# A change to a kernel

A Trainium2 kernel in Tile for eight cores. Each change is traced through the code before it is run; then its result is given, and at the end why.

## The inputs

From the reference program:

~~~python
kernel_name = 'mk_xattn_ffn_d1_seqx_r2_7ba9de'
~~~

The reference program's inputs, by name, type and shape, before any split over the cores:

~~~text
x: bfloat16 [2, 2048, 512]
ctx_1024: bfloat16 [2, 128, 512]
L0_xattn_Wq: bfloat16 [512, 512]
L0_xattn_Wk: bfloat16 [512, 512]
L0_xattn_Wv: bfloat16 [512, 512]
L0_xattn_Wcq: bfloat16 [512, 512]
L0_xattn_Wck: bfloat16 [512, 512]
L0_xattn_Wcv: bfloat16 [512, 512]
L0_xattn_gamma: bfloat16 [512]
L0_xattn_beta: bfloat16 [512]
L0_xattn_W1: bfloat16 [512, 512]
L0_xattn_b1: bfloat16 [512]
L0_ffn_wg: bfloat16 [32, 512]
L0_ffn_w1: bfloat16 [32, 512, 512]
L0_ffn_w2: bfloat16 [32, 512, 512]
L0_ffn_w3: bfloat16 [32, 512, 512]
L0_ffn_sw1: bfloat16 [512, 512]
L0_ffn_sw2: bfloat16 [512, 512]
L0_ffn_sw3: bfloat16 [512, 512]
~~~

## The kernel

This version passes the check below. Parts that the changes do not touch are left out, as marked.

~~~python
import numpy as np
import ml_dtypes
from concourse import bass, mybir
BF = mybir.dt.bfloat16
F32 = mybir.dt.float32
I32 = mybir.dt.int32
U32 = mybir.dt.uint32
ALU = mybir.AluOpType
ACTF = mybir.ActivationFunctionType
AX = mybir.AxisListType
GROUPS = [list(range(8))]
CHIP = ("core_a", "core_b", "hbm")
CAP = 640
NTOK = 4096
SCALE = 1.0 / float(np.sqrt(512.0))
def input_shard_spec():
    return {
        "x": ("core_a", None, None),
        "ctx_1024": ("core_a", None, None),
        "L0_ffn_w1": (CHIP, None, None),
        "L0_ffn_w2": (CHIP, None, None),
        "L0_ffn_w3": (CHIP, None, None),
    }
def _consts():
    bf = ml_dtypes.bfloat16
    ident = np.eye(128, dtype=np.float32)
    U = np.triu(np.ones((128, 128), np.float32))
# ... lines 28 to 33 left out
    L = np.zeros((128, 128), np.float32)
# ... lines 35 to 53 left out
def kernel(tc, ins, outs):
# ... lines 55 to 57 left out
    W = {k[3:] if k.startswith("L0_") else k: v for k, v in ins.items()}
# ... lines 59 to 64 left out
    agd = nc.dram_tensor("agd", [NTOK, 512], BF)
    gatd = nc.dram_tensor("gatd", [NTOK, 512], BF)
    ypd = nc.dram_tensor("ypd", [NTOK + CAP, 512], BF)
    PS = tc.psum_pool(name="psum", bufs=1)
    pers = tc.sbuf_pool(name="pers", bufs=1)
    with pers as pp, PS as ps:
        def psS():
            return ps.tile([128, 512], F32, name="psS", tag="S", bufs=4)
        def psT():
            return ps.tile([128, 512], BF, name="psT", tag="T", bufs=2)
        def psO():
            return ps.tile([128, 512], F32, name="psO", tag="O", bufs=2)
        pid = nc.sync.partition_id()
        c = pid % 4
        ident = pp.tile([128, 128], BF, name="ident")
        nc.scalar.dma_start(out=ident[:], in_=ident_d[:, :])
        eps5 = pp.tile([128, 1], F32, name="eps5")
        eps3 = pp.tile([128, 1], F32, name="eps3")
# ... lines 83 to 85 left out
        xnT = pp.tile([128, 4, 512], BF, name="xnT")
        base = pp.tile([128, 4, 512], F32, name="base")
        wsend = pp.tile([128, 8, 4, 4], BF, name="wsend")
        wown = pp.tile([128, 8, 4, 4], BF, name="wown")
        ones = pp.tile([128, 128], BF, name="ones")
        nc.vector.memset(ones[:], 1.0)
        def loadw(name, pool, eng=nc.sync, tag=None, bufs=1):
            t = pool.tile([128, 4, 512], BF, name=name, tag=tag or name, bufs=bufs)
            eng.dma_start(out=t[:], in_=W[name].rearrange("(k p) h -> p k h", p=128))
            return t
        fr_cm = tc.sbuf_pool(name="front", bufs=1)
        at_cm = tc.sbuf_pool(name="attn", bufs=1, side="right")
        fp = fr_cm.__enter__()
        ap = at_cm.__enter__()
        xv = x[0].rearrange("(g i p) d -> i p g d", i=4, p=128)
        xk = [(fp if i == 0 else ap).tile([128, 4, 512], BF, name=f"xk{i}") for i in range(4)]
        def loadx(i):
            src = xv[bass.ds((c + i) % 4, 1)].rearrange("o p g d -> (o p) g d")
            nc.sync.dma_start(out=xk[i][:], in_=src)
        wk = loadw("xattn_Wk", ap, eng=nc.scalar, tag="raw", bufs=3)
        loadx(0)
        wq = loadw("xattn_Wq", ap, eng=nc.scalar)
        loadx(1)
        loadx(2)
        loadx(3)
        mask = ap.tile([128, 512], BF, name="mask")
        nc.sync.dma_start(out=mask[:], in_=mask_d[bass.ds(c, 1), :, :].rearrange("o p k -> (o p) k"))
        ctxs = ap.tile([128, 512], BF, name="ctxs")
        nc.sync.dma_start(out=ctxs[:], in_=W["ctx_1024"][0])
        wv = loadw("xattn_Wv", fp)
        wck = loadw("xattn_Wck", ap, tag="raw", bufs=3)
        wcq = loadw("xattn_Wcq", ap, tag="raw", bufs=3)
        gbc = fp.tile([128, 512], BF, name="gbc")
        bbc = fp.tile([128, 512], BF, name="bbc")
        gv, bv = W["xattn_gamma"], W["xattn_beta"]
        gT = fp.tile([128, 4], BF, name="gT")
        bT = fp.tile([128, 4], BF, name="bT")
        nc.sync.dma_start(out=gT[:], in_=gv.rearrange("(k p) -> p k", p=128), allow_slow_non_contiguous=True)
        nc.sync.dma_start(out=bT[:], in_=bv.rearrange("(k p) -> p k", p=128), allow_slow_non_contiguous=True)
        nc.sync.dma_start(out=gbc[:], in_=gv.rearrange("(o d) -> o d", o=1).to_broadcast([128, 512]))
        nc.sync.dma_start(out=bbc[:], in_=bv.rearrange("(o d) -> o d", o=1).to_broadcast([128, 512]))
        wcv = loadw("xattn_Wcv", ap, tag="raw", bufs=3)
        w1 = loadw("xattn_W1", ap, tag="raw", bufs=3)
        b1row = fp.tile([1, 512], BF, name="b1row")
        nc.sync.dma_start(out=b1row[:], in_=W["xattn_b1"].rearrange("(o d) -> o d", o=1))
        wgs = fp.tile([32, 512], BF, name="wgs")
        nc.sync.dma_start(out=wgs[:], in_=W["ffn_wg"][:, :])
        Um = pp.tile([128, 128], BF, name="Um")
        nc.sync.dma_start(out=Um[:], in_=U_d[:, :])
        Lm = pp.tile([128, 128], BF, name="Lm")
        nc.sync.dma_start(out=Lm[:], in_=L_d[:, :])
        slt = pp.tile([128, 20], F32, name="slt")
        nc.sync.dma_start(out=slt[:], in_=sl_d[:, :])
        zt = pp.tile([128, 512], BF, name="zt")
        nc.vector.memset(zt[:], 0.0)
        def load_expert(e, pool):
            res = []
            for nm in ("ffn_w1", "ffn_w3", "ffn_w2"):
                t = pool.tile([128, 4, 512], BF, name=f"{nm}_{e}")
                nc.sync.dma_start(out=t[:], in_=W[nm][e].rearrange("(k p) h -> p k h", p=128))
                res.append(t)
            return res
        def stats(pool, src, mv=None, tagp=""):
            st = pool.tile([128, 6], F32, name="st", tag="st", bufs=8)
            nc.vector.bn_stats(st[:], src)
            if mv is None:
                mv = pool.tile([128, 2], F32, name="mv", tag="mv", bufs=8)[:]
            nc.vector.bn_aggr(mv, st[:])
            return mv
        def rstd_of(pool, var, eps, n=1):
            lnv = pool.tile([128, n], F32, name=f"lnv{n}", tag=f"lnv{n}", bufs=8)
            nc.scalar.activation(lnv[:], var, ACTF.Ln, bias=eps)
            rs = pool.tile([128, n], F32, name=f"rs{n}", tag=f"rs{n}", bufs=8)
            nc.scalar.activation(rs[:], lnv[:], ACTF.Exp, scale=-0.5)
            return rs
        def nbias(pool, mean, rs, n=1):
            nbt = pool.tile([128, n], F32, name=f"nbt{n}", tag=f"nbt{n}", bufs=8)
            nc.vector.scalar_tensor_tensor(nbt[:], mean, -1.0, rs[:], ALU.mult, ALU.mult)
            return nbt
        def ln_act(pool, dst, src, mv, rs):
            nbt = nbias(pool, mv[:, 0:1], rs)
            nc.scalar.activation(dst, src, ACTF.Identity, bias=nbt[:], scale=rs[:])
        def ev_act(o, i):
            nc.scalar.copy(o, i)
        def ev_dve(o, i):
            nc.vector.tensor_copy(o, i)
        def transpose4(src, dstT, ev):
            pt = psT()
            for k in range(4):
                nc.tensor.transpose(pt[:, k * 128:(k + 1) * 128], src[:, k * 128:(k + 1) * 128], ident[:])
            ev(dstT, pt[:].rearrange("p (k s) -> p k s", k=4))
        def transpose_w(src, dst, ev):
            for dchunk in range(4):
                pt = psT()
                for k in range(4):
                    nc.tensor.transpose(pt[:, k * 128:(k + 1) * 128], src[:, k, dchunk * 128:(dchunk + 1) * 128], ident[:])
                ev(dst[:, dchunk, :], pt[:])
        h = [(fp if i == 0 else ap).tile([128, 4, 512], BF, name=f"h{i}") for i in range(4)]
        hT = ap.tile([128, 4, 2048], BF, name="hT")
        def ln0(i):
            mv = ap.tile([128, 4, 2], F32, name="mv4", tag="mv4", bufs=4)
            for g in range(4):
                stats(ap, xk[i][:, g, :], mv[:, g, :])
            rs = rstd_of(ap, mv[:, :, 1], eps5[:], 4)
            nbt = nbias(ap, mv[:, :, 0], rs, 4)
            for g in range(4):
                o, src = h[i][:, g, :], xk[i][:, g, :]
                if i == 2:
                    nc.scalar.activation(o, src, ACTF.Identity, bias=nbt[:, g:g + 1], scale=rs[:, g:g + 1])
                else:
                    eng = nc.gpsimd if i == 3 else nc.vector
                    eng.tensor_scalar(o, src, mv[:, g, 0:1], rs[:, g:g + 1], ALU.subtract, ALU.mult)
                col = g * 512 + i * 128
                transpose4(o, hT[:, :, col:col + 128], ev_dve if i == 2 else ev_act)
        wkT = ap.tile([128, 4, 512], BF, name="wkT", tag="wT")
        transpose_w(wk, wkT, ev_act)
        ln0(0)
        def hown(k):
            return hT[:, k, :].rearrange("p (g r) -> p g r", g=4)[:, :, 0:128]
        QT = ap.tile([128, 4, 512], BF, name="QT")
        for dd in range(4):
            po = psO()
            for k in range(4):
                nc.tensor.matmul(po[:], wq[:, k, dd * 128:(dd + 1) * 128], hown(k), start=(k == 0), stop=(k == 3))
            ev_act(QT[:, dd, :], po[:])
        ln0(1)
        QpT = ap.tile([128, 4, 512], BF, name="QpT")
        for f in range(4):
            po = psO()
            for k in range(4):
                nc.tensor.matmul(po[:], wkT[:, k, f * 128:(f + 1) * 128], QT[:, k, :], start=(k == 0), stop=(k == 3))
            nc.scalar.activation(QpT[:, f, :], po[:], ACTF.Copy, scale=SCALE)
        ln0(2)
        ln0(3)
        def prep():
            ctxT = ap.tile([128, 4, 128], BF, name="ctxT")
            transpose4(ctxs, ctxT[:], ev_dve)
            wcqT = ap.tile([128, 4, 512], BF, name="wcqT", tag="wT")
            transpose_w(wcq, wcqT, ev_act)
            KcT = ap.tile([128, 4, 128], BF, name="KcT")
            po = psO()
            for dd in range(4):
                for k in range(4):
                    nc.tensor.matmul(po[:, dd * 128:(dd + 1) * 128], wck[:, k, dd * 128:(dd + 1) * 128], ctxT[:, k, :], start=(k == 0), stop=(k == 3))
            ev_act(KcT[:].rearrange("p a b -> p (a b)"), po[:])
            Mr = ap.tile([128, 4, 128], BF, name="Mr")
            Mg = fp.tile([128, 4, 128], BF, name="Mg")
            po = psO()
            for ee in range(4):
                for k in range(4):
                    nc.tensor.matmul(po[:, ee * 128:(ee + 1) * 128], wcqT[:, k, ee * 128:(ee + 1) * 128], KcT[:, k, :], start=(k == 0), stop=(k == 3))
            nc.scalar.activation(Mr[:].rearrange("p a b -> p (a b)"), po[:], ACTF.Copy, scale=SCALE)
            for k in range(4):
                nc.gpsimd.tensor_scalar(Mg[:, k, :], Mr[:, k, :], gT[:, k:k + 1], None, ALU.mult)
            po = psO()
            for k in range(4):
                nc.tensor.matmul(po[0:1, 0:128], bT[:, k:k + 1], Mr[:, k, :], start=(k == 0), stop=(k == 3))
            bM = fp.tile([1, 128], BF, name="bM")
            nc.scalar.copy(bM[:], po[0:1, 0:128])
            Vc = fp.tile([128, 512], BF, name="Vc")
            po = psO()
            for k in range(4):
                nc.tensor.matmul(po[:], ctxT[:, k, :], wcv[:, k, :], start=(k == 0), stop=(k == 3))
            nc.vector.tensor_tensor(Vc[:], po[:], bbc[:], ALU.add)
            w1g = fp.tile([128, 4, 512], BF, name="w1g")
            for k in range(4):
                nc.gpsimd.tensor_scalar(w1g[:, k, :], w1[:, k, :], gT[:, k:k + 1], None, ALU.mult)
            po = psO()
            for k in range(4):
                nc.tensor.matmul(po[0:1, :], bT[:, k:k + 1], w1[:, k, :], start=(k == 0), stop=(k == 3))
            b1p = fp.tile([1, 512], BF, name="b1p")
            nc.vector.tensor_tensor(b1p[:], po[0:1, :], b1row[:], ALU.add)
            dg = fp.tile([128, 4, 128], BF, name="dg")
            for k in range(4):
                nc.gpsimd.tensor_scalar(dg[:, k, :], ident[:], gT[:, k:k + 1], None, ALU.mult)
            wgT = fp.tile([128, 4, 32], BF, name="wgT")
            pt = psT()
            for k in range(4):
                nc.tensor.transpose(pt[:, k * 32:(k + 1) * 32], wgs[:, k * 128:(k + 1) * 128], ident[0:32, 0:32])
            nc.vector.tensor_copy(wgT[:].rearrange("p a b -> p (a b)"), pt[:, 0:128])
            return Mg, bM, Vc, w1g, b1p, dg, wgT
        agv = agd.ap().rearrange("(r t p) f -> t p r f", t=4, p=128)
        def attend(j):
            ng = j + 1
            Ss = []
            mx = ap.tile([128, 4], F32, name="mx", tag="mx", bufs=4)
            for g in range(ng):
                S = psS()
                for k in range(4):
                    nc.tensor.matmul(S[:], QpT[:, k, j * 128:(j + 1) * 128], hT[:, k, g * 512:(g + 1) * 512], start=(k == 0), stop=(k == 3 and g < j))
                if g == j:
                    nc.tensor.matmul(S[:], ident[:], mask[:], start=False, stop=True)
                nc.vector.reduce_max(mx[:, g:g + 1], S[:], axis=AX.X, negate=True)
                Ss.append(S)
            if ng > 1:
                nb = ap.tile([128, 1], F32, name="nb", tag="nb", bufs=4)
                nc.vector.tensor_reduce(nb[:], mx[:, 0:ng], axis=AX.X, op=ALU.min)
                nb = nb[:]
            else:
                nb = mx[:, 0:1]
            P = ap.tile([128, 2048], BF, name="P", tag="P", bufs=2)
            ls = ap.tile([128, 4], F32, name="ls", tag="ls", bufs=4)
            PT = ap.tile([128, 16, 128], BF, name="PT", tag="PT", bufs=2)
            for g in range(ng):
                nc.scalar.activation(P[:, g * 512:(g + 1) * 512], Ss[g][:], ACTF.Exp, bias=nb, accum_out=ls[:, g:g + 1])
                transpose4(P[:, g * 512:(g + 1) * 512], PT[:, g * 4:(g + 1) * 4, :], ev_dve)
            if ng > 1:
                l = fp.tile([128, 1], F32, name="l", tag="l", bufs=4)
                nc.vector.reduce_sum(l[:], ls[:, 0:ng], axis=AX.X)
                l = l[:]
            else:
                l = ls[:, 0:1]
            epl = fp.tile([128, 1], F32, name="epl", tag="epl", bufs=4)
            nc.vector.scalar_tensor_tensor(epl[:], l, 1e-3, l, ALU.mult, ALU.mult)
            dl = fp.tile([128, 128], BF, name="dl", tag="dl", bufs=4)
            nc.vector.tensor_scalar(dl[:], ident[:], l, None, ALU.mult)
            po = psO()
            nk = 4 * ng
            for dd in range(4):
                for kt in range(nk):
                    g, i = kt // 4, kt % 4
                    nc.tensor.matmul(po[:, dd * 128:(dd + 1) * 128], h[i][:, g, dd * 128:(dd + 1) * 128], PT[:, kt, :], start=(kt == 0), stop=(kt == nk - 1))
            oT = fp.tile([128, 4, 128], BF, name="oT", tag="oT", bufs=4)
            ev_act(oT[:].rearrange("p a b -> p (a b)"), po[:])
            return oT, epl, dl
        att = {}
        cross = []
        def chain(j, cc):
            psC = psO if j < 2 else psS
            oT, epl, dl = att[j]
            Mg, bM, Vc, w1g, b1p, dg, wgT = cross
            po = psC()
            for k in range(4):
                nc.tensor.matmul(po[:], oT[:, k, :], wv[:, k, :], start=(k == 0), stop=False)
            nc.tensor.matmul(po[:], dl[:], h[0][:, j, :], start=False, stop=True)
            mv = stats(fp, po[:])
            rs = rstd_of(fp, mv[:, 1:2], epl[:])
            xh = fp.tile([128, 512], BF, name="xh", tag="xh", bufs=4)
            ln_act(fp, xh[:], po[:], mv, rs)
            xhT = fp.tile([128, 4, 128], BF, name="xhT", tag="xhT", bufs=4)
            transpose4(xh, xhT[:], ev_act)
            yield
            sc = psC()
            for k in range(4):
                nc.tensor.matmul(sc[:, 0:128], xhT[:, k, :], Mg[:, k, :], start=(k == 0), stop=False)
            nc.tensor.matmul(sc[:, 0:128], ones[0:1, :], bM[:], start=False, stop=True)
            nb2 = fp.tile([128, 1], F32, name="nb2", tag="nb2", bufs=4)
            nc.vector.reduce_max(nb2[:], sc[:, 0:128], axis=AX.X, negate=True)
            pc = fp.tile([128, 128], BF, name="pc", tag="pc", bufs=4)
            l2 = fp.tile([128, 1], F32, name="l2", tag="l2", bufs=4)
            nc.scalar.activation(pc[:], sc[:, 0:128], ACTF.Exp, bias=nb2[:], accum_out=l2[:])
            nc.vector.reciprocal(l2[:], l2[:])
            nc.vector.tensor_scalar(pc[:], pc[:], l2[:], None, ALU.mult)
            pt = psT()
            nc.tensor.transpose(pt[:, 0:128], pc[:], ident[:])
            pcT = fp.tile([128, 128], BF, name="pcT", tag="pcT", bufs=4)
            ev_dve(pcT[:], pt[:, 0:128])
            yield
            pa = psC()
            nc.tensor.matmul(pa[:], pcT[:], Vc[:], start=True, stop=False)
            for k in range(4):
                nc.tensor.matmul(pa[:, k * 128:(k + 1) * 128], xhT[:, k, :], dg[:, k, :], start=False, stop=(k == 3))
            mv = stats(fp, pa[:])
            rs = rstd_of(fp, mv[:, 1:2], eps3[:])
            xh2 = fp.tile([128, 512], BF, name="xh2", tag="xh", bufs=4)
            ln_act(fp, xh2[:], pa[:], mv, rs)
            xh2T = fp.tile([128, 4, 128], BF, name="xh2T", tag="xhT", bufs=4)
            transpose4(xh2, xh2T[:], ev_act)
            h3 = fp.tile([128, 512], BF, name="h3r", tag="h3r", bufs=3)
            nc.gpsimd.tensor_tensor(h3[:], xh2[:], gbc[:], ALU.mult)
            nc.gpsimd.tensor_tensor(h3[:], h3[:], bbc[:], ALU.add)
            yield
            pf = psC()
            for k in range(4):
                nc.tensor.matmul(pf[:], xh2T[:, k, :], w1g[:, k, :], start=(k == 0), stop=False)
            nc.tensor.matmul(pf[:], ones[0:1, :], b1p[:], start=False, stop=True)
            fh = fp.tile([128, 512], F32, name="fh", tag="fh", bufs=2)
            nc.vector.scalar_tensor_tensor(fh[:], pf[:], 0.0, h3[:], ALU.max, ALU.add)
            mv = stats(fp, fh[:])
            rs = rstd_of(fp, mv[:, 1:2], eps3[:])
            xh3 = fp.tile([128, 512], BF, name="xh3", tag="xh3", bufs=4)
            ln_act(fp, xh3[:], fh[:], mv, rs)
            nc.gpsimd.tensor_tensor(xh3[:], xh3[:], gbc[:], ALU.mult)
            nc.gpsimd.tensor_tensor(xh3[:], xh3[:], bbc[:], ALU.add)
            nc.vector.scalar_tensor_tensor(base[:, j, :], xh3[:], 0.0, xk[0][:, j, :], ALU.max, ALU.add)
            yield
            mv = stats(fp, base[:, j, :])
            rs = rstd_of(fp, mv[:, 1:2], eps5[:])
            xn = fp.tile([128, 512], BF, name="xn", tag="xn", bufs=4)
            ln_act(fp, xn[:], base[:, j, :], mv, rs)
            cc.remote_dma_broadcast_einops(agv[j], xn[:], remote_sem=cc.sems[j], repeat="R p f -> S p R f")
            transpose4(xn, xnT[:, :, j * 128:(j + 1) * 128], ev_dve)
            yield
            lg = psC()
            for k in range(4):
                nc.tensor.matmul(lg[:, 0:32], xnT[:, k, j * 128:(j + 1) * 128], wgT[:, k, :], start=(k == 0), stop=(k == 3))
            lgs = lg[:, 0:32]
            gs = fp.tile([128, 8], F32, name="gs", tag="gs", bufs=2)
            nc.vector.tensor_reduce(gs[:], lgs.rearrange("p (g e) -> p g e", g=8), axis=AX.X, op=ALU.max)
            g8 = fp.tile([128, 8], F32, name="g8", tag="g8", bufs=2)
            nc.vector.max(g8[:], gs[:])
            nmx = fp.tile([128, 1], F32, name="nmx", tag="nmx", bufs=4)
            nc.vector.tensor_scalar(nmx[:], g8[:, 0:1], -1.0, None, ALU.mult)
            ex = fp.tile([128, 32], F32, name="ex", tag="ex", bufs=2)
            Z = fp.tile([128, 1], F32, name="Z", tag="Z", bufs=4)
            nc.scalar.activation(ex[:], lgs, ACTF.Exp, bias=nmx[:], accum_out=Z[:])
            pen = fp.tile([128, 8], F32, name="pen", tag="pen", bufs=2)
            nc.vector.tensor_scalar(pen[:], gs[:], g8[:, 3:4], -1e30, ALU.is_lt, ALU.mult)
            ml = fp.tile([128, 8, 4], F32, name="ml", tag="ml", bufs=2)
            nc.vector.tensor_tensor(ml[:], lgs.rearrange("p (g e) -> p g e", g=8), pen[:].unsqueeze(2).to_broadcast([128, 8, 4]), ALU.add)
            m8 = fp.tile([128, 8], F32, name="m8", tag="m8", bufs=2)
# ... lines 397 to 399 left out
            we = fp.tile([128, 32], F32, name="we", tag="we", bufs=2)
            ss = fp.tile([128, 1], F32, name="ss", tag="ss", bufs=4)
            nc.vector.scalar_tensor_tensor(we[:], mlf, m8[:, 3:4], ex[:], ALU.is_ge, ALU.mult, accum_out=ss[:])
            nc.vector.scalar_tensor_tensor(ss[:], Z[:], 1e-9, ss[:], ALU.mult, ALU.add)
            nc.vector.reciprocal(ss[:], ss[:])
            nc.vector.tensor_scalar(wsend[:, :, j, :], we[:].rearrange("p (g e) -> p g e", g=8), ss[:], None, ALU.mult)
            yield
        iotaA = pp.tile([128, 32, 128], BF, name="iotaA")
        iotaB = pp.tile([128, 20, 128], BF, name="iotaB")
        codeB = pp.tile([128, 32, 4], BF, name="codeB")
        np1 = pp.tile([128, 1], F32, name="np1")
        def iotas():
            nc.gpsimd.iota(iotaA[:], pattern=[[1, 32], [0, 128]], base=0, channel_multiplier=0, allow_small_or_imprecise_dtypes=True)
            nc.gpsimd.iota(iotaB[:], pattern=[[1, 20], [0, 128]], base=0, channel_multiplier=0, allow_small_or_imprecise_dtypes=True)
            nc.gpsimd.iota(codeB[:], pattern=[[1, 32], [0, 4]], base=0, channel_multiplier=0, allow_small_or_imprecise_dtypes=True)
            nc.gpsimd.iota(np1[:], pattern=[[0, 1]], base=1, channel_multiplier=1, allow_small_or_imprecise_dtypes=True)
        with tc.collective(replica_groups=GROUPS, shared_outs=[agd[:, :], wown[:]], sems=5) as cc:
            att[0] = attend(0)
            att[1] = attend(1)
            cross.extend(prep())
            iotas()
            gens = {}
            def step(j):
                if j not in gens:
                    gens[j] = chain(j, cc)
                next(gens[j])
            step(0)
            att[2] = attend(2)
            step(0)
            step(1)
            att[3] = attend(3)
            at_cm.__exit__(None, None, None)
            b1_cm = tc.sbuf_pool(name="back1", bufs=1, side="right", reuse_waits="tile")
            b1 = b1_cm.__enter__()
            xe = b1.tile([128, 20, 512], BF, name="xe")
            xw2 = load_w = None
            exw = [None] * 4
            b2_cm = None
            rest1 = {}
            b2_cm = tc.sbuf_pool(name="back2", bufs=1, side="right", reuse_waits="tile")
            ex2t = [[b1.tile([128, 4, 512], BF, name=f"ffn{n}_{e}") for n in (1, 3, 2)] for e in (2, 3)]
            b1b = dict(
                xeT=[b1.tile([128, 4, CAP], BF, name=f"xeT{n}") for n in range(2)],
                hE=[b1.tile([128, 4, CAP], BF, name=f"hE{n}") for n in range(2)],
            )
            sgt = [b1.tile([128, 512], BF, name=f"sg{n}") for n in range(3)]
            yot = [b1.tile([128, 512], BF, name=f"yo{n}") for n in range(6)]
            b2 = b2_cm.__enter__()
            sw1 = loadw("ffn_sw1", b2)
            sw3 = loadw("ffn_sw3", b2)
            sw2 = loadw("ffn_sw2", b2)
            exw[0] = load_expert(0, b2)
            ypf = ypd.ap()[0:NTOK, :].rearrange("(p a) d -> p a d", p=128)
            for z in range(4):
                nc.sync.dma_start(out=ypf[:, z * 8:(z + 1) * 8, :], in_=zt[:].unsqueeze(1).to_broadcast([128, 8, 512]))
            exw[1] = load_expert(1, b2)
            for e in (2, 3):
                exw[e] = ex2t[e - 2]
                for t, nm in zip(exw[e], ("ffn_w1", "ffn_w3", "ffn_w2")):
                    nc.sync.dma_start(out=t[:], in_=W[nm][e].rearrange("(k p) h -> p k h", p=128))
            for j in (0, 1, 2, 0, 1, 2, 3, 0, 1, 2, 3, 0, 1, 2, 3, 1, 2, 3, 2, 3, 3):
                step(j)
            cc.remote_dma_broadcast_einops(
                wown[:].rearrange("p r j e -> p r (j e)"), wsend[:].rearrange("p r j e -> p r (j e)"),
                remote_sem=cc.sems[4], rearrange="R p S f -> S p R f")
            cc.wait_inc(cc.sems[4], 16, acquire=[wown[:]])
            for j in range(4):
                cc.wait_inc(cc.sems[j], 16, acquire=[agd[:, :]])
        fr_cm.__exit__(None, None, None)
        rt_cm = tc.sbuf_pool(name="route", bufs=1, reuse_waits="tile")
        idr = pp.tile([128, 3, 20], F32, name="idr")
        idf = pp.tile([128, 20], F32, name="idf")
        emp = pp.tile([128, 20], F32, name="emp")
        wsl = pp.tile([128, 20], F32, name="wsl")
        gi = [pp.tile([128, 5], I32, name=f"gi{e}") for e in range(4)]
        si = [pp.tile([128, 5], I32, name=f"si{e}") for e in range(4)]
        with rt_cm as rp:
            M = rp.tile([128, 128], BF, name="M")
# ... lines 478 to 481 left out
            Cb = rp.tile([128, 128], BF, name="Cb")
# ... lines 483 to 486 left out
            pf_ = rp.tile([128, 128], F32, name="pf_")
            nc.vector.scalar_tensor_tensor(pf_[:], M[:], -8192.0, pps[:, 0:128], ALU.mult, ALU.add)
            pi = rp.tile([128, 128], I32, name="pi")
            nc.vector.tensor_scalar(pi[:], pf_[:], 8191.0, None, ALU.add)
            lo_i = rp.tile([128, 128], I32, name="lo_i")
            hi_i = rp.tile([128, 128], I32, name="hi_i")
            lo = rp.tile([128, 128], BF, name="lo")
            hi = rp.tile([128, 128], BF, name="hi")
            nc.vector.tensor_scalar(hi_i[:], pi[:], 5, None, ALU.arith_shift_right)
            nc.vector.tensor_copy(hi[:], hi_i[:])
            B0 = rp.tile([128, 20, 128], BF, name="B0")
            nc.vector.tensor_tensor(B0[:], iotaB[:], hi[:].unsqueeze(1).to_broadcast([128, 20, 128]), ALU.is_equal)
            B = rp.tile([128, 3, 20, 128], BF, name="B")
# ... lines 500 to 502 left out
            A = rp.tile([128, 32, 128], BF, name="A")
# ... lines 504 to 527 left out
        cnt = dict(sg=0, yo=0)
        def rot(lst, key):
            t = lst[cnt[key] % len(lst)]
            cnt[key] += 1
            return t
# ... lines 533 to 543 left out
        for t in range(4):
# ... lines 545 to 547 left out
            nc.vector.tensor_tensor(base[:, t, :], po[:], base[:, t, :], ALU.add)
        def expert(e):
            w1e, w3e, w2e = exw[e]
            xeT = b1b["xeT"][e % 2]
# ... lines 552 to 582 left out
        with tl_cm as tp:
            ev = [tp.tile([128, 8, 512], BF, name=f"ev{t}") for t in range(4)]
# ... lines 585 to 588 left out
            with gt_cm as gp:
                ga = [gp.tile([128, 8, 512], BF, name=f"ga{t}") for t in range(4)]
                ypv = ypd.ap()[0:NTOK, :].rearrange("(s t p) f -> t s p f", t=4, p=128)
                ov = out[:, :, :].rearrange("b (j c p) d -> j b p c d", j=4, c=4)
                with tc.collective(replica_groups=GROUPS, shared_outs=[t[:] for t in ev] + [t[:] for t in ga], sems=8) as cc:
# ... lines 594 to 597 left out
                    for t in range(4):
# ... lines 599 to 602 left out
                        fin = tp.tile([128, 512], BF, name="fin", tag="fin", bufs=4)
# ... lines 604 to 611 left out
~~~

## The check

Each version is built for the chip and then run in the instruction-level simulator with its race detector on. The run must end, and the outputs must be finite and agree with the reference within bounds. A version can fail by a data race, a semaphore race, a deadlock, NaN or inf, wrong values, a read of memory that it has not written, or a refusal by the build. The simulator fills memory that was never written with NaN and refuses most reads of bytes that still belong to an earlier tile. Tile gives a tile its slot at its first write; tiles of one tag take their slots in the order in which the code first writes them, while other ready work may be reordered; a deadlock over slots is found when the kernel is built. The race detector takes semaphore waits and drains, with what follows from them, as order. Queue order serves between TensorE's matmuls and transposes, except in the row-tile case below; on another engine it does not order a compute instruction's write after an earlier compute instruction's read, whatever the distance. It also counts as data races, when nothing orders them, two engines on one PSUM bank and 32-partition quadrant, reads included; two matmuls from different row tiles of one tiling mode into one bank and quadrant; and two Pool instructions in which different Q7 cores both read or both write the same 16 partitions, the cores being counted from each operand's start partition. A wait on an engine's compute instruction covers its earlier compute instructions. Most reads of SBUF or PSUM bytes last written under another tensor's name are refused, padding included.

## Change 1, to the kernel above

~~~diff
--- before.py
+++ after.py
@@ -104,8 +104,8 @@
             nc.sync.dma_start(out=xk[i][:], in_=src)
         wk = loadw("xattn_Wk", ap, eng=nc.scalar, tag="raw", bufs=3)
         loadx(0)
-        wq = loadw("xattn_Wq", ap, eng=nc.scalar)
         loadx(1)
+        wq = loadw("xattn_Wq", ap)
         loadx(2)
         loadx(3)
         mask = ap.tile([128, 512], BF, name="mask")
@@ -128,6 +128,8 @@
         w1 = loadw("xattn_W1", ap, tag="raw", bufs=3)
         b1row = fp.tile([1, 512], BF, name="b1row")
         nc.sync.dma_start(out=b1row[:], in_=W["xattn_b1"].rearrange("(o d) -> o d", o=1))
+        brow = fp.tile([1, 512], BF, name="brow")
+        nc.sync.dma_start(out=brow[:], in_=bv.rearrange("(o d) -> o d", o=1))
         wgs = fp.tile([32, 512], BF, name="wgs")
         nc.sync.dma_start(out=wgs[:], in_=W["ffn_wg"][:, :])
         Um = pp.tile([128, 128], BF, name="Um")
@@ -187,16 +189,11 @@
             for g in range(4):
                 stats(ap, xk[i][:, g, :], mv[:, g, :])
             rs = rstd_of(ap, mv[:, :, 1], eps5[:], 4)
-            nbt = nbias(ap, mv[:, :, 0], rs, 4)
             for g in range(4):
-                o, src = h[i][:, g, :], xk[i][:, g, :]
-                if i == 2:
-                    nc.scalar.activation(o, src, ACTF.Identity, bias=nbt[:, g:g + 1], scale=rs[:, g:g + 1])
-                else:
-                    eng = nc.gpsimd if i == 3 else nc.vector
-                    eng.tensor_scalar(o, src, mv[:, g, 0:1], rs[:, g:g + 1], ALU.subtract, ALU.mult)
+                o = h[i][:, g, :]
+                nc.vector.tensor_scalar(o, xk[i][:, g, :], mv[:, g, 0:1], rs[:, g:g + 1], ALU.subtract, ALU.mult)
                 col = g * 512 + i * 128
-                transpose4(o, hT[:, :, col:col + 128], ev_dve if i == 2 else ev_act)
+                transpose4(o, hT[:, :, col:col + 128], ev_act)
         wkT = ap.tile([128, 4, 512], BF, name="wkT", tag="wT")
         transpose_w(wk, wkT, ev_act)
         ln0(0)
@@ -229,41 +226,59 @@
                     nc.tensor.matmul(po[:, dd * 128:(dd + 1) * 128], wck[:, k, dd * 128:(dd + 1) * 128], ctxT[:, k, :], start=(k == 0), stop=(k == 3))
             ev_act(KcT[:].rearrange("p a b -> p (a b)"), po[:])
             Mr = ap.tile([128, 4, 128], BF, name="Mr")
-            Mg = fp.tile([128, 4, 128], BF, name="Mg")
+            Mg = ap.tile([128, 4, 128], BF, name="Mg")
             po = psO()
             for ee in range(4):
                 for k in range(4):
                     nc.tensor.matmul(po[:, ee * 128:(ee + 1) * 128], wcqT[:, k, ee * 128:(ee + 1) * 128], KcT[:, k, :], start=(k == 0), stop=(k == 3))
             nc.scalar.activation(Mr[:].rearrange("p a b -> p (a b)"), po[:], ACTF.Copy, scale=SCALE)
             for k in range(4):
-                nc.gpsimd.tensor_scalar(Mg[:, k, :], Mr[:, k, :], gT[:, k:k + 1], None, ALU.mult)
+                nc.vector.tensor_scalar(Mg[:, k, :], Mr[:, k, :], gT[:, k:k + 1], None, ALU.mult)
             po = psO()
             for k in range(4):
                 nc.tensor.matmul(po[0:1, 0:128], bT[:, k:k + 1], Mr[:, k, :], start=(k == 0), stop=(k == 3))
-            bM = fp.tile([1, 128], BF, name="bM")
+            bM = ap.tile([1, 128], BF, name="bM")
             nc.scalar.copy(bM[:], po[0:1, 0:128])
+            po = psO()
+            nc.tensor.matmul(po[:, 0:128], ones[0:1, :], bM[:], start=True, stop=True)
+            bMb = fp.tile([128, 128], F32, name="bMb")
+            nc.scalar.copy(bMb[:], po[:, 0:128])
+            Mgc = fp.tile([128, 4, 128], BF, name="Mgc")
+            po = psO()
+            for k in range(4):
+                nc.tensor.matmul(po[:, 0:128], ones[:], Mg[:, k, :], start=(k == 0), stop=(k == 3))
+            for k in range(4):
+                nc.vector.scalar_tensor_tensor(Mgc[:, k, :], po[:, 0:128], -1.0 / 512.0, Mg[:, k, :], ALU.mult, ALU.add)
             Vc = fp.tile([128, 512], BF, name="Vc")
             po = psO()
             for k in range(4):
                 nc.tensor.matmul(po[:], ctxT[:, k, :], wcv[:, k, :], start=(k == 0), stop=(k == 3))
             nc.vector.tensor_tensor(Vc[:], po[:], bbc[:], ALU.add)
-            w1g = fp.tile([128, 4, 512], BF, name="w1g")
-            for k in range(4):
-                nc.gpsimd.tensor_scalar(w1g[:, k, :], w1[:, k, :], gT[:, k:k + 1], None, ALU.mult)
+            Cg = fp.tile([128, 4, 512], BF, name="Cg")
+            for k in range(4):
+                nc.gpsimd.tensor_scalar(Cg[:, k, :], gbc[:], -1.0 / 512.0, None, ALU.mult)
+                kk = slice(k * 128, (k + 1) * 128)
+                nc.vector.scalar_tensor_tensor(Cg[:, k, kk], ident[:], gT[:, k:k + 1], Cg[:, k, kk], ALU.mult, ALU.add)
+            w1g = ap.tile([128, 4, 512], BF, name="w1g")
+            for k in range(4):
+                nc.vector.tensor_scalar(w1g[:, k, :], w1[:, k, :], gT[:, k:k + 1], None, ALU.mult)
+            po = psO()
+            for k in range(4):
+                nc.tensor.matmul(po[:], ones[:], w1g[:, k, :], start=(k == 0), stop=(k == 3))
+            w1c = fp.tile([128, 4, 512], BF, name="w1c")
+            for k in range(4):
+                nc.vector.scalar_tensor_tensor(w1c[:, k, :], po[:], -1.0 / 512.0, w1g[:, k, :], ALU.mult, ALU.add)
             po = psO()
             for k in range(4):
                 nc.tensor.matmul(po[0:1, :], bT[:, k:k + 1], w1[:, k, :], start=(k == 0), stop=(k == 3))
             b1p = fp.tile([1, 512], BF, name="b1p")
             nc.vector.tensor_tensor(b1p[:], po[0:1, :], b1row[:], ALU.add)
-            dg = fp.tile([128, 4, 128], BF, name="dg")
-            for k in range(4):
-                nc.gpsimd.tensor_scalar(dg[:, k, :], ident[:], gT[:, k:k + 1], None, ALU.mult)
             wgT = fp.tile([128, 4, 32], BF, name="wgT")
             pt = psT()
             for k in range(4):
                 nc.tensor.transpose(pt[:, k * 32:(k + 1) * 32], wgs[:, k * 128:(k + 1) * 128], ident[0:32, 0:32])
             nc.vector.tensor_copy(wgT[:].rearrange("p a b -> p (a b)"), pt[:, 0:128])
-            return Mg, bM, Vc, w1g, b1p, dg, wgT
+            return Mgc, bMb, Vc, Cg, w1c, b1p, wgT
         agv = agd.ap().rearrange("(r t p) f -> t p r f", t=4, p=128)
         def attend(j):
             ng = j + 1
@@ -277,6 +292,7 @@
                     nc.tensor.matmul(S[:], ident[:], mask[:], start=False, stop=True)
                 nc.vector.reduce_max(mx[:, g:g + 1], S[:], axis=AX.X, negate=True)
                 Ss.append(S)
+                yield
             if ng > 1:
                 nb = ap.tile([128, 1], F32, name="nb", tag="nb", bufs=4)
                 nc.vector.tensor_reduce(nb[:], mx[:, 0:ng], axis=AX.X, op=ALU.min)
@@ -289,6 +305,7 @@
             for g in range(ng):
                 nc.scalar.activation(P[:, g * 512:(g + 1) * 512], Ss[g][:], ACTF.Exp, bias=nb, accum_out=ls[:, g:g + 1])
                 transpose4(P[:, g * 512:(g + 1) * 512], PT[:, g * 4:(g + 1) * 4, :], ev_dve)
+                yield
             if ng > 1:
                 l = fp.tile([128, 1], F32, name="l", tag="l", bufs=4)
                 nc.vector.reduce_sum(l[:], ls[:, 0:ng], axis=AX.X)
@@ -299,7 +316,7 @@
             nc.vector.scalar_tensor_tensor(epl[:], l, 1e-3, l, ALU.mult, ALU.mult)
             dl = fp.tile([128, 128], BF, name="dl", tag="dl", bufs=4)
             nc.vector.tensor_scalar(dl[:], ident[:], l, None, ALU.mult)
-            po = psO()
+            po = psS()
             nk = 4 * ng
             for dd in range(4):
                 for kt in range(nk):
@@ -307,74 +324,107 @@
                     nc.tensor.matmul(po[:, dd * 128:(dd + 1) * 128], h[i][:, g, dd * 128:(dd + 1) * 128], PT[:, kt, :], start=(kt == 0), stop=(kt == nk - 1))
             oT = fp.tile([128, 4, 128], BF, name="oT", tag="oT", bufs=4)
             ev_act(oT[:].rearrange("p a b -> p (a b)"), po[:])
-            return oT, epl, dl
+            att[j] = (oT, epl, dl)
+            yield
         att = {}
         cross = []
         def chain(j, cc):
             psC = psO if j < 2 else psS
             oT, epl, dl = att[j]
-            Mg, bM, Vc, w1g, b1p, dg, wgT = cross
+            Mgc, bMb, Vc, Cg, w1c, b1p, wgT = cross
+            def small(name):
+                return fp.tile([128, 1], F32, name=name, tag=name, bufs=4)
+            pat = psC()
+            for d in range(4):
+                dd = slice(d * 128, (d + 1) * 128)
+                for k in range(4):
+                    nc.tensor.matmul(pat[:, dd], wv[:, k, dd], oT[:, k, :], start=(k == 0), stop=False)
+                nc.tensor.matmul(pat[:, dd], h[0][:, j, dd], dl[:], start=False, stop=True)
             po = psC()
             for k in range(4):
                 nc.tensor.matmul(po[:], oT[:, k, :], wv[:, k, :], start=(k == 0), stop=False)
             nc.tensor.matmul(po[:], dl[:], h[0][:, j, :], start=False, stop=True)
+            aT = fp.tile([128, 4, 128], BF, name="aT", tag="aT", bufs=4)
+            ev_act(aT[:].rearrange("p a b -> p (a b)"), pat[:])
             mv = stats(fp, po[:])
-            rs = rstd_of(fp, mv[:, 1:2], epl[:])
-            xh = fp.tile([128, 512], BF, name="xh", tag="xh", bufs=4)
-            ln_act(fp, xh[:], po[:], mv, rs)
-            xhT = fp.tile([128, 4, 128], BF, name="xhT", tag="xhT", bufs=4)
-            transpose4(xh, xhT[:], ev_act)
+            lv = small("lv")
+            nc.scalar.activation(lv[:], mv[:, 1:2], ACTF.Ln, bias=epl[:])
+            r1 = small("r1")
+            nc.scalar.activation(r1[:], lv[:], ACTF.Exp, scale=-0.5)
+            s1 = small("s1")
+            nc.scalar.activation(s1[:], lv[:], ACTF.Exp, scale=0.5)
+            ep2 = small("ep2")
+            nc.vector.scalar_tensor_tensor(ep2[:], s1[:], 1e-3, s1[:], ALU.mult, ALU.mult)
             yield
             sc = psC()
             for k in range(4):
-                nc.tensor.matmul(sc[:, 0:128], xhT[:, k, :], Mg[:, k, :], start=(k == 0), stop=False)
-            nc.tensor.matmul(sc[:, 0:128], ones[0:1, :], bM[:], start=False, stop=True)
-            nb2 = fp.tile([128, 1], F32, name="nb2", tag="nb2", bufs=4)
-            nc.vector.reduce_max(nb2[:], sc[:, 0:128], axis=AX.X, negate=True)
+                nc.tensor.matmul(sc[:, 0:128], aT[:, k, :], Mgc[:, k, :], start=(k == 0), stop=(k == 3))
+            sct = fp.tile([128, 128], F32, name="sct", tag="sct", bufs=4)
+            nc.vector.scalar_tensor_tensor(sct[:], sc[:, 0:128], r1[:], bMb[:], ALU.mult, ALU.add)
+            nb2 = small("nb2")
+            nc.vector.reduce_max(nb2[:], sct[:], axis=AX.X, negate=True)
             pc = fp.tile([128, 128], BF, name="pc", tag="pc", bufs=4)
-            l2 = fp.tile([128, 1], F32, name="l2", tag="l2", bufs=4)
-            nc.scalar.activation(pc[:], sc[:, 0:128], ACTF.Exp, bias=nb2[:], accum_out=l2[:])
+            l2 = small("l2")
+            nc.scalar.activation(pc[:], sct[:], ACTF.Exp, bias=nb2[:], accum_out=l2[:])
             nc.vector.reciprocal(l2[:], l2[:])
-            nc.vector.tensor_scalar(pc[:], pc[:], l2[:], None, ALU.mult)
+            nc.vector.tensor_scalar(pc[:], pc[:], l2[:], s1[:], ALU.mult, ALU.mult)
+            pbt = psC()
+            pb = psC()
+            for d in range(4):
+                dd = slice(d * 128, (d + 1) * 128)
+                for k in range(4):
+                    nc.tensor.matmul(pbt[:, dd], Cg[:, k, dd], aT[:, k, :], start=(k == 0 and d == 0), stop=False)
+            for k in range(4):
+                nc.tensor.matmul(pb[:], aT[:, k, :], Cg[:, k, :], start=(k == 0), stop=False)
             pt = psT()
             nc.tensor.transpose(pt[:, 0:128], pc[:], ident[:])
             pcT = fp.tile([128, 128], BF, name="pcT", tag="pcT", bufs=4)
             ev_dve(pcT[:], pt[:, 0:128])
             yield
-            pa = psC()
-            nc.tensor.matmul(pa[:], pcT[:], Vc[:], start=True, stop=False)
-            for k in range(4):
-                nc.tensor.matmul(pa[:, k * 128:(k + 1) * 128], xhT[:, k, :], dg[:, k, :], start=False, stop=(k == 3))
-            mv = stats(fp, pa[:])
-            rs = rstd_of(fp, mv[:, 1:2], eps3[:])
-            xh2 = fp.tile([128, 512], BF, name="xh2", tag="xh", bufs=4)
-            ln_act(fp, xh2[:], pa[:], mv, rs)
-            xh2T = fp.tile([128, 4, 128], BF, name="xh2T", tag="xhT", bufs=4)
-            transpose4(xh2, xh2T[:], ev_act)
-            h3 = fp.tile([128, 512], BF, name="h3r", tag="h3r", bufs=3)
-            nc.gpsimd.tensor_tensor(h3[:], xh2[:], gbc[:], ALU.mult)
-            nc.gpsimd.tensor_tensor(h3[:], h3[:], bbc[:], ALU.add)
+            nc.tensor.matmul(pb[:], pcT[:], Vc[:], start=False, stop=True)
+            for d in range(4):
+                dd = slice(d * 128, (d + 1) * 128)
+                nc.tensor.matmul(pbt[:, dd], Vc[:, dd], pcT[:], start=False, stop=(d == 3))
+            bTt = fp.tile([128, 4, 128], BF, name="bTt", tag="bTt", bufs=4)
+            mv = stats(fp, pb[:])
+            ev_act(bTt[:].rearrange("p a b -> p (a b)"), pbt[:])
+            lv = small("lv")
+            nc.scalar.activation(lv[:], mv[:, 1:2], ACTF.Ln, bias=ep2[:])
+            s2 = fp.tile([128, 1], BF, name="s2", tag="s2", bufs=4)
+            nc.scalar.activation(s2[:], lv[:], ACTF.Exp, scale=0.5)
+            ep3 = small("ep3")
+            nc.vector.scalar_tensor_tensor(ep3[:], s2[:], 1e-3, s2[:], ALU.mult, ALU.mult)
+            pt = psT()
+            nc.tensor.transpose(pt[0:1, 0:128], s2[:], ident[:])
+            s2r = fp.tile([1, 128], BF, name="s2r", tag="s2r", bufs=4)
+            ev_dve(s2r[:], pt[0:1, 0:128])
             yield
             pf = psC()
-            for k in range(4):
-                nc.tensor.matmul(pf[:], xh2T[:, k, :], w1g[:, k, :], start=(k == 0), stop=False)
-            nc.tensor.matmul(pf[:], ones[0:1, :], b1p[:], start=False, stop=True)
-            fh = fp.tile([128, 512], F32, name="fh", tag="fh", bufs=2)
-            nc.vector.scalar_tensor_tensor(fh[:], pf[:], 0.0, h3[:], ALU.max, ALU.add)
+            pg = psC()
+            for k in range(4):
+                nc.tensor.matmul(pf[:], bTt[:, k, :], w1c[:, k, :], start=(k == 0), stop=False)
+            nc.tensor.matmul(pf[:], s2r[:], b1p[:], start=False, stop=True)
+            for k in range(4):
+                nc.tensor.matmul(pg[:], bTt[:, k, :], Cg[:, k, :], start=(k == 0), stop=False)
+            nc.tensor.matmul(pg[:], s2r[:], brow[:], start=False, stop=True)
+            fr = fp.tile([128, 512], BF, name="fr", tag="fr", bufs=3)
+            nc.scalar.activation(fr[:], pf[:], ACTF.Relu)
+            fh = fp.tile([128, 512], F32, name="fh", tag="fh", bufs=3)
+            nc.vector.tensor_tensor(fh[:], pg[:], fr[:], ALU.add)
             mv = stats(fp, fh[:])
-            rs = rstd_of(fp, mv[:, 1:2], eps3[:])
-            xh3 = fp.tile([128, 512], BF, name="xh3", tag="xh3", bufs=4)
-            ln_act(fp, xh3[:], fh[:], mv, rs)
-            nc.gpsimd.tensor_tensor(xh3[:], xh3[:], gbc[:], ALU.mult)
-            nc.gpsimd.tensor_tensor(xh3[:], xh3[:], bbc[:], ALU.add)
-            nc.vector.scalar_tensor_tensor(base[:, j, :], xh3[:], 0.0, xk[0][:, j, :], ALU.max, ALU.add)
-            yield
+            rs = rstd_of(fp, mv[:, 1:2], ep3[:])
+            yield
+            t1 = fp.tile([128, 512], BF, name="t1", tag="t1", bufs=3)
+            nc.vector.scalar_tensor_tensor(t1[:], fh[:], mv[:, 0:1], gbc[:], ALU.subtract, ALU.mult)
+            nc.vector.scalar_tensor_tensor(t1[:], t1[:], rs[:], bbc[:], ALU.mult, ALU.add)
+            nc.vector.scalar_tensor_tensor(base[:, j, :], t1[:], 0.0, xk[0][:, j, :], ALU.max, ALU.add)
             mv = stats(fp, base[:, j, :])
             rs = rstd_of(fp, mv[:, 1:2], eps5[:])
             xn = fp.tile([128, 512], BF, name="xn", tag="xn", bufs=4)
-            ln_act(fp, xn[:], base[:, j, :], mv, rs)
+            nc.vector.tensor_scalar(xn[:], base[:, j, :], mv[:, 0:1], rs[:], ALU.subtract, ALU.mult)
+            yield
             cc.remote_dma_broadcast_einops(agv[j], xn[:], remote_sem=cc.sems[j], repeat="R p f -> S p R f")
-            transpose4(xn, xnT[:, :, j * 128:(j + 1) * 128], ev_dve)
+            transpose4(xn, xnT[:, :, j * 128:(j + 1) * 128], ev_act)
             yield
             lg = psC()
             for k in range(4):
@@ -414,20 +464,36 @@
             nc.gpsimd.iota(codeB[:], pattern=[[1, 32], [0, 4]], base=0, channel_multiplier=0, allow_small_or_imprecise_dtypes=True)
             nc.gpsimd.iota(np1[:], pattern=[[0, 1]], base=1, channel_multiplier=1, allow_small_or_imprecise_dtypes=True)
         with tc.collective(replica_groups=GROUPS, shared_outs=[agd[:, :], wown[:]], sems=5) as cc:
-            att[0] = attend(0)
-            att[1] = attend(1)
             cross.extend(prep())
-            iotas()
             gens = {}
-            def step(j):
+            agen = {j: attend(j) for j in range(4)}
+            def step(j, n=1):
                 if j not in gens:
                     gens[j] = chain(j, cc)
-                next(gens[j])
+                for _ in range(n):
+                    next(gens[j])
+            def astep(j, n=1):
+                for _ in range(n):
+                    next(agen[j])
+            astep(0, 3)
+            astep(1, 5)
+            astep(2, 3)
             step(0)
-            att[2] = attend(2)
+            astep(2, 3)
             step(0)
             step(1)
-            att[3] = attend(3)
+            astep(2, 1)
+            astep(3, 1)
+            step(0)
+            step(1)
+            astep(3, 3)
+            step(0)
+            step(1)
+            astep(3, 4)
+            iotas()
+            step(0)
+            step(1)
+            astep(3, 1)
             at_cm.__exit__(None, None, None)
             b1_cm = tc.sbuf_pool(name="back1", bufs=1, side="right", reuse_waits="tile")
             b1 = b1_cm.__enter__()
@@ -457,8 +523,12 @@
                 exw[e] = ex2t[e - 2]
                 for t, nm in zip(exw[e], ("ffn_w1", "ffn_w3", "ffn_w2")):
                     nc.sync.dma_start(out=t[:], in_=W[nm][e].rearrange("(k p) h -> p k h", p=128))
-            for j in (0, 1, 2, 0, 1, 2, 3, 0, 1, 2, 3, 0, 1, 2, 3, 1, 2, 3, 2, 3, 3):
-                step(j)
+            for j in (2, 3, 2, 3, 0, 2, 3, 1, 2, 3, 0, 2, 3, 1, 2, 3, 2, 3):
+                for _ in [0]:
+                    try:
+                        step(j)
+                    except StopIteration:
+                        pass
             cc.remote_dma_broadcast_einops(
                 wown[:].rearrange("p r j e -> p r (j e)"), wsend[:].rearrange("p r j e -> p r (j e)"),
                 remote_sem=cc.sems[4], rearrange="R p S f -> S p R f")
~~~

### Trace

1. Hunks in order.
 - `wq` load moves from the scalar queue to sync, after `loadx(1)`.
 - New `brow` [1,512] in `fp`, filled by DMA from `bv`.
 - `ln0`: `nbt` goes; all normalisation is on VectorE, all evacuation on ScalarE.
 - `prep`: `Mg`, `bM`, `w1g` go to `ap`; new `bMb`, `Mgc`, `Cg`, `w1c`; `dg` goes; tag O.
 - `attend` becomes a generator; its `po` moves from tag O to tag S.
 - `chain` is rewritten: tags O (j<2) or S, two tiles at a time, `pbt`/`pb` held over a yield; new SBUF tags.
 - Driver: `astep`/`step` interleave, `iotas()` later.
 - Final loop: new list of 18 steps inside a `try`.

2. `wq`, `brow`. `loadw` writes all of `wq` before the QT matmuls. `brow` is written whole under its own name and first read by `nc.tensor.matmul(pg[:], s2r[:], brow[:], ...)`. Tile sets the waits from tile accesses. Closed.

3. `ln0`. `tensor_scalar` takes two F32 pointer scalars, `mv[:, g, 0:1]` and `rs[:, g:g + 1]`, in one dtype as the Trainium skill (scalar operands page) requires. `h[3]` is still written under its name before `transpose4`. Closed.

4. `prep` operands. `Mgc` reads `po` from PSUM and `Mg` from SBUF, so one PSUM input. `Cg[:, k, :]` is filled whole by GpSimd from SBUF `gbc`, then its diagonal block is updated in place by VectorE, a tile dependency. `bM` is written before the ones matmul, on partition 0 on both sides. Each `po` is released before two more O tiles are needed: `Mgc` and `w1c` read the latest one only. `ones[:]` times `Mg` sums over partitions and k, and -1/512 gives the mean. Closed.

5. `attend` yields: ng + ng + 1.
 - j=0: 3, and `astep(0, 3)`.
 - j=1: 5, and `astep(1, 5)`.
 - j=2: 7, and 3+3+1 = 7.
 - j=3: 9, and 1+3+4+1 = 9.
 Each `att[j]` is set before `chain(j)` starts: `att[0]`, `att[1]` before the first steps; `att[2]`, `att[3]` before the final loop. Closed.

6. Can tag O (2 slots) lock? First writes run pat0, po0, sc0, pbt0, pb0, pat1, po1, sc1, pbt1, pb1, pf0, pg0, pf1, pg1. pat1 needs pbt0 or pb0 released, which happens in stage 3 of chain 0, later in the code. The release of pbt0 there, by `ev_act` to `bTt`, needs `pcT` and `Vc`, and no O slot; `ev_act` to `aT` then frees pat1, whose slot po1 can take. The T tile of s2r0 is written before that of pcT1, and no T tile between hangs on pat1. pf0 waits for pbt1 or pb1; pbt1 is released in stage 3 of chain 1 by `ev_act` to `bTt`, which needs nothing of pf0, and pg0 can take the slot of pf0 after the Relu. No cycle.

7. Tag S (4 slots). attend(3) holds four S tiles; the po of attend(2) comes before three of them and is freed by `ev_act`. In the final loop the order is pat2, po2, pat3, po3, sc2, pbt2, pb2, sc3, pbt3, pb3: pbt3 takes the slot of sc2, pb3 that of sc3, both freed within stage 2. pf2 follows stage 3 of chain 2. No cycle.

8. PSUM bits. `pbt` uses `start=(k == 0 and d == 0)`; the PSUM page of the Trainium skill says a first matmul clears the whole bank's bits, so columns 128 to 511 are overwritten at k=0 and then accumulate. The `Vc` matmuls of stage 3 have start False and add. `pat` starts each d chunk anew, but the earlier chunk is already complete. The row term is added to `pb` once. Closed.

9. Arithmetic of the scale. `pc` is multiplied by l2 and s1, so `pb` is s1 times the normalised sum; `ep2` is 1e-3·s1². s2 carries the remaining scale into `pf`, `pg` through `s2r`, and `ep3` is 1e-3·s2². The forms agree. The s2 transpose is bf16 in and out, 128 columns. Closed.

10. Space, in bytes per partition, after `attn` closes.
 - pers: 29408 (iotaA 8192, base 8192, iotaB 5120, xnT 4096, the rest 3808).
 - front: fixed tiles 29504; `oT`, `dl`, `l`, `epl` 5376; aT 4096, sct 2048, pc and pcT 2048, bTt 4096, s2 and s2r 1152, fr 3072, fh 6144, t1 3072, xn 4096; seven small tags 896; stats and rstd 1024; gate 1408. Sum 68032.
 - back1: 20480+24576+10240+10240+3072+6144 = 74752. back2: 12288+24576 = 36864.
 Total 209056 against about 212992 usable (SBUF page). The printed tiles fit with about 3,800 to spare.

11. `chain` yields, counted by their last line: `ep2` (1), `pcT` (2), `s2r` (3), `rs` from `ep3` (4), `xn` (5), broadcast and `transpose4` (6), `wsend` (7). The old body had six; the xn stage is now cut in two. So every chain needs seven steps.

12. Steps before the final loop. step(0): after `astep(2, 3)`, before the first step(1), after `astep(3, 1)`, after `astep(3, 3)`, after `iotas()`: 5. step(1): the last four of those places: 4.

13. Steps in `(2, 3, 2, 3, 0, 2, 3, 1, 2, 3, 0, 2, 3, 1, 2, 3, 2, 3)`: 2 occurs 7 times, 3 occurs 7 times, 0 twice, 1 twice; 7+7+2+2 = 18, the list's length. Totals: chain 0 has 5+2 = 7, chain 2 has 7, chain 3 has 7, chain 1 has 4+2 = 6.

14. What does the sixth step of chain 1 reach? Step 5 writes `xn`; step 6 issues `cc.remote_dma_broadcast_einops(agv[j], xn[:], remote_sem=cc.sems[j], ...)` and the transposes, then stops at the yield. So `sems[1]` is raised and the wait for 16 is met: no hang. Stage 7 for j=1 is never generated: no `lg`, no `we`, and no `nc.vector.tensor_scalar(wsend[:, :, j, :], ...)` with j=1. The `try` catches a generator that ends early, not one left unfinished.

15. Does anything else write `wsend[:, :, 1, :]`? `wsend` is created after lines 83 to 85, so those cannot fill it; the printed code has no memset of it, and chains 0, 2, 3 write only j = 0, 2, 3. The part left out of `chain` (397 to 399) lies inside the stage that does not run for j=1. Yet `wsend[:].rearrange("p r j e -> p r (j e)")` sends the whole tile. For each of 8 groups, 4 of 16 elements, 8 bytes, were never written.

16. The send is met on every schedule: each core reads never-written bytes of `wsend` and ships them to all `wown`, from which the routing takes its weights. Those bytes hold the NaN fill, so if the read itself were let through, NaN or missing routes for a quarter of the tokens would follow. The source read comes first. No earlier certain fault appeared: slots, space and operands closed in steps 4 to 10. The forecast is a read of memory never written.

Verdict before the run: it reads memory that it has not written, or goes out of bounds (chance of passing: 4 in 100).

### Result

The version read memory that it had not written, or went out of bounds.

~~~text
concourse.bass_interp.WorkerFailure: Worker process crashed during simulation: 3 (exit code 1), 6 (exit code 1)
Worker 3 raised RuntimeError: Attempt to read data for sbuf tensor wsend_111 (id: 11) accessed memory that's partially uninitialized
(The other workers' errors are in this exception's `raised`, and on stderr.)
~~~

## Trying a fix

Steps 11 to 15 found it: worker 3's message names `wsend_111` as partially uninitialized, which is the column `wsend[:, :, 1, :]` that chain 1 leaves unwritten after six of seven stages. The repair must supply its seventh step before the send; chains 0, 2 and 3 need none.

~~~diff
--- before.py
+++ after.py
@@ -524,5 +524,5 @@
                 for t, nm in zip(exw[e], ("ffn_w1", "ffn_w3", "ffn_w2")):
                     nc.sync.dma_start(out=t[:], in_=W[nm][e].rearrange("(k p) h -> p k h", p=128))
-            for j in (2, 3, 2, 3, 0, 2, 3, 1, 2, 3, 0, 2, 3, 1, 2, 3, 2, 3):
+            for j in (2, 3, 2, 3, 0, 2, 3, 1, 2, 3, 0, 2, 3, 1, 2, 3, 1, 2, 3):
                 for _ in [0]:
                     try:
~~~

Chain 1 now takes 4 + 3 = 7 steps, so its last stage writes `wsend[:, :, 1, :]` before the send. It takes one O tile, `lg`, whose earlier O users are already released, and gate tags whose slots free within the stage; no byte of SBUF is added. The remaining risk is a fault hidden so far: the bf16 error of the unnormalised chain, or a race after the send. Neither shows in the printed lines. Chance of passing: 85 in 100.

The patched version passed the check.

The run confirms that one more step for chain 1 cures the fault: `wsend` is now written whole before the send, and the values are within bounds (the patched version was not run on a chip). It gives up no part of the change; with the step in place, Tile orders the send after the writes of column 1 as it does for the other three. Any place for that step after chain 1's sixth step and before the `wsend` broadcast would fill the same bytes.

## Why change 1 failed

The rule is the check's refusal of reads of unwritten memory; the broadcast takes all of `wsend[:]` as its source. Before the change each chain had six yields and got six steps: 2 + 4 for chain 0, 1 + 5 for chain 1, and six in the list for each of chains 2 and 3. A chip would be harmed too (not run): by the code, every core would push uncomputed weights for a quarter of its tokens into the peers' `wown`.

The trace in hindsight. The forecast was right. Steps 11 to 15 decided it.

Step 7 is wrong in one point. It says the `po` of attend(2) "comes before three of them"; `astep(2, 1)` precedes `astep(3, 1)`, so it comes before all four. Its no-cycle finding does not depend on this. In step 8 the "row term" of `pb` can only be the `Vc` product: the one-row matmuls, with `s2r` as their stationary operand, go to `pf` and `pg`.

Step 10 leaves out any tiles that the lines not shown may hold, as it says with "printed tiles"; its sum of 209056 recounts. The failing version was built and reached the simulator, so space and slot order held. The patched version, whose `chain` and `prep` are the same, shows that operands and scale hold for the check.

To carry over. When a generator gains a yield and its driver is rewritten, count the yields against the steps for each index, since a `try` around `next` that swallows `StopIteration` lets a step list run too long silently and does nothing to reveal one too short.
